# A change to a kernel

A Trainium2 kernel in Tile for eight cores. Each change is traced through the code before it is run; then its result is given, and at the end why.

## The inputs

From the reference program:

~~~python
kernel_name = 'mk_decoder_postln_d1_seqx_r8_1d619e'
~~~

The reference program's inputs, by name, type and shape, before any split over the cores:

~~~text
x: bfloat16 [4, 256, 128]
ctx_1024: bfloat16 [4, 256, 128]
L0_attn_w_qkv: bfloat16 [128, 384]
L0_attn_b_qkv: bfloat16 [384]
L0_attn_w_out: bfloat16 [128, 128]
L0_attn_b_out: bfloat16 [128]
L0_xattn_Wq: bfloat16 [128, 128]
L0_xattn_bq: bfloat16 [128]
L0_xattn_Wk: bfloat16 [128, 128]
L0_xattn_bk: bfloat16 [128]
L0_xattn_Wv: bfloat16 [128, 128]
L0_xattn_bv: bfloat16 [128]
L0_xattn_Wo: bfloat16 [128, 128]
L0_xattn_bo: bfloat16 [128]
L0_ffn_router_w: bfloat16 [16, 128]
L0_ffn_gate_up_w: bfloat16 [16, 128, 256]
L0_ffn_down_w: bfloat16 [16, 128, 128]
L0_ffn_shared_gate_w: bfloat16 [256, 128]
L0_ffn_shared_up_w: bfloat16 [256, 128]
L0_ffn_shared_down_w: bfloat16 [128, 256]
~~~

## The kernel

This version passes the check below.

~~~python
import ml_dtypes
import numpy as np
import concourse.bass as bass
from concourse import mybir
AF = mybir.ActivationFunctionType
ALU = mybir.AluOpType
AX = mybir.AxisListType
dt = mybir.dt
F32, F16, BF16 = dt.float32, dt.float16, dt.bfloat16
SHIFT = 6.5
NEG = -30000.0
R8 = 8 ** -0.5
DEN_LO, DEN_HI, PMAX = 2e-3, 6e4, 6e4
def input_shard_spec():
    return {
        "x": (("core_a", "core_b"), None, None),
        "ctx_1024": (("core_a", "core_b"), None, None),
    }
def _tables():
    p = np.arange(128)
    eye = np.eye(128)
    perm = np.zeros((128, 128))
    perm[p ^ 4, p] = 1.0
    k, q = np.arange(64)[:, None], np.arange(64)[None, :]
    nb = np.zeros((128, 2, 64))
    nb[:64, 0] = np.where(k <= q, 0.0, NEG)
    nb[:64, 1] = np.where(q <= k, 0.0, NEG)
    ii = np.zeros((128, 128))
    ii[:64] = np.concatenate([np.eye(64), np.eye(64)], 1)
    hm = (p[:, None] // 8 % 4 == np.arange(4)[None, :]).astype(np.float32)
    inv = 1.0 / 10000.0 ** (2.0 * (p % 4).astype(np.float32) / 8.0)
    ang = inv[:, None] * np.arange(256, dtype=np.float32)[None, :]
    cos, sin = np.cos(ang), np.sin(ang) * np.where(p % 8 < 4, -1.0, 1.0)[:, None]
    f = lambda *a: np.concatenate(a, 1).astype(np.float16)
    b = lambda *a: np.concatenate(a, 1).astype(ml_dtypes.bfloat16).view(np.float16)
    ch = np.concatenate([hm.view(np.float16), f(hm)], 1)
    return ch, np.concatenate([f(eye, nb.reshape(128, 128), ii), b(perm)], 1), f(cos, sin)
def kernel(tc, ins, outs):
    nc = tc.nc
    out = outs[0][:, :, :]
    ins = {k: v[tuple(slice(None) for _ in v.shape)] for k, v in ins.items()}
    with tc.sbuf_pool(name="sb", bufs=1) as sb, tc.psum_pool(name="ps", bufs=1) as ps:
        every = sb.tile([128, 1024], BF16, name="every")
        with tc.manual_schedule():
            body = _Body(tc, nc, ins, sb, ps, every)
            mine = body.run()
        with tc.If(body.flag < 4096):
            body.safe()
        with tc.collective(replica_groups=[list(range(8))], shared_outs=[every[:]], sems=1) as cc:
            (recv,) = cc.sems
            cc.remote_dma_broadcast_einops(every[:], mine[:], remote_sem=recv, repeat="R (a b) f -> S (R a) (b f)", sizes={"b": 8})
            cc.wait_inc(recv, 16, acquire=[every[:]])
        nc.sync.dma_start(out=out.rearrange("b s f -> (b s f)").rearrange("(p k) -> p k", p=128), in_=every[:])
class _Body:
    def __init__(self, tc, nc, ins, sb, ps, every):
        self.tc, self.nc, self.ins, self.sb, self.ps, self.every = tc, nc, ins, sb, ps, every
        self.sfx = ""
    def T(self, shape, dtype, name):
        return self.sb.tile(shape, dtype, name=name + self.sfx)
    def M(self, shape=(128, 512), dtype=F32):
        return self.ps.tile(list(shape), dtype, name="m", tag="m", bufs=2)
    def D(self, shape=(128, 2, 512), dtype=F32):
        return self.ps.tile(list(shape), dtype, name="D", tag="D", bufs=3)
    def warm(self, ap, n):
        for _ in range(n):
            w = ap.shape[-1]
            rhs = self.wz[:].unsqueeze(1).broadcast_to([128, w // 128, 128])
            self.nc.tensor.matmul(ap.rearrange("p (a b) -> p a b", b=128), lhsT=self.wz[:], rhs=rhs, start=True, stop=True)
    def clamp(self, p):
        self.nc.vector.tensor_scalar(out=p, in0=p, scalar1=PMAX, scalar2=None, op0=ALU.min)
    def attn_out(self, po, rc, pt, between=lambda: None):
        DVE, PE = self.nc.vector, self.nc.tensor
        DVE.reciprocal(out=rc, in_=po[:, :, 8])
        on = self.T([128, 16, 8], F16, "on")
        DVE.tensor_tensor(out=on[:], in0=po[:, :, 0:8], in1=rc.unsqueeze(2).broadcast_to([128, 16, 8]), op=ALU.mult)
        between()
        PE.transpose(pt[:], on[:].rearrange("p h d -> p (h d)"), self.id16)
        oT = self.T([128, 128], F16, "oT")
        DVE.tensor_copy(out=oT[:], in_=pt[:])
        return oT
    def rstd(self, py, pvar, sq=None):
        ACT, PE = self.nc.scalar, self.nc.tensor
        sq = self.T([128, 128], F16, "sq")
        ACT.activation(sq[:], py, AF.Square, scale=128 ** -0.5)
        PE.matmul(pvar[:], lhsT=self.onesm[:], rhs=sq[:], start=True, stop=True)
        lr = self.T([128, 2, 128], F32, "lr")
        ACT.activation(lr[:, 0], pvar[:], AF.Ln, bias=1e-5)
        ACT.activation(lr[:, 1], lr[:, 0], AF.Exp, scale=-0.5)
        return lr[:, 1]
    def run(self):
        nc, ins, T, M, D = self.nc, self.ins, self.T, self.M, self.D
        PE, ACT, DVE, POOL, SP = nc.tensor, nc.scalar, nc.vector, nc.gpsimd, nc.sync
        chnp, c1np, c2np = _tables()
        chd = nc.inline_tensor(chnp, name="tab_ch")
        c1d = nc.inline_tensor(c1np, name="tab_c1")
        c2d = nc.inline_tensor(c2np, name="tab_c2")
        xo = T([128, 2, 128], BF16, "xo")
        ch = T([128, 12], F16, "ch")
        c1 = T([128, 512], F16, "c1")
        wqkv = T([128, 384], BF16, "wqkv")
        bqkv = T([128, 384], BF16, "bqkv")
        ctx = T([128, 2, 128], BF16, "ctx")
        wx = T([128, 4, 128], BF16, "wx")
        c2 = self.c2 = T([128, 2, 256], F16, "c2")
        wout = T([128, 128], BF16, "wout")
        bx = T([128, 5, 128], BF16, "bx")
        rw = T([16, 128], BF16, "rw")
        sgu = T([128, 2, 2, 128], BF16, "sgu")
        sd = T([128, 2, 128], BF16, "sd")
        gu = self.gu = T([128, 16, 256], BF16, "gu")
        dw = self.dw = T([128, 16, 128], BF16, "dw")
        def row(k):
            return ins[k].rearrange("(o e) -> o e", o=1)
        own = self.own = T([128, 128], F16, "own")
        DVE.memset(own[:], 0.0)
        DVE.memset(bqkv[:], 0.0)
        SP.dma_start(out=xo[:], in_=ins["x"][0].rearrange("(t p) d -> p t d", p=128))
        ACT.dma_start(out=wqkv[:], in_=ins["L0_attn_w_qkv"])
        SP.dma_start(out=bqkv[0:1, :], in_=row("L0_attn_b_qkv"))
        SP.dma_start(out=ch[:], in_=chd[:])
        SP.dma_start(out=ctx[:], in_=ins["ctx_1024"][0].rearrange("(t p) d -> p t d", p=128))
        SP.dma_start(out=c1[:], in_=c1d[:])
        SP.dma_start(out=wx[:, 0, :], in_=ins["L0_xattn_Wk"])
        SP.dma_start(out=c2[:].rearrange("p a b -> p (a b)"), in_=c2d[:])
        SP.dma_start(out=wout[:], in_=ins["L0_attn_w_out"])
        SP.dma_start(out=wx[:, 2, :], in_=ins["L0_xattn_Wq"])
        SP.dma_start(out=wx[:, 1, :], in_=ins["L0_xattn_Wv"])
        SP.dma_start(out=wx[:, 3, :], in_=ins["L0_xattn_Wo"])
        SP.dma_start(out=sgu[:, 0], in_=ins["L0_ffn_shared_gate_w"].rearrange("(t p) d -> p t d", p=128))
        SP.dma_start(out=sgu[:, 1], in_=ins["L0_ffn_shared_up_w"].rearrange("(t p) d -> p t d", p=128))
        SP.dma_start(out=sd[:], in_=ins["L0_ffn_shared_down_w"].rearrange("c (t s) -> c t s", t=2))
        SP.dma_start(out=rw[:], in_=ins["L0_ffn_router_w"])
        SP.dma_start(out=gu[:], in_=ins["L0_ffn_gate_up_w"].rearrange("e d h -> d e h"))
        SP.dma_start(out=dw[:], in_=ins["L0_ffn_down_w"].rearrange("e h c -> h e c"))
        hmf = ch[:, 0:8].bitcast(F32)
        hm = ch[:, 8:12]
        id16 = self.id16 = c1[:, 0:128]
        ii = self.ii = c1[0:64, 256:384]
        pm = c1[:, 384:512].bitcast(BF16)
        ACT.preload_act_table_set("natural_log_exp_and_others")
        wz = self.wz = T([128, 128], BF16, "wz")
        DVE.memset(wz[:], 0.0)
        ones = self.ones = T([128, 256], BF16, "ones")
        DVE.memset(ones[:], 1.0)
        DVE.memset(bx[:], 0.0)
        bp = T([128, 2, 16, 2, 4], BF16, "bp")
        DVE.memset(bp[:], 0.0)
        half = self.half = DVE.snap(DVE.partition_id() % 2)
        v9 = self.v9 = T([128, 16, 9], F16, "v9")
        vn = self.vn = T([128, 4, 2, 2, 9], F16, "vn")
        pN = self.pN = T([128, 4, 2, 128], F16, "pN")
        cv9 = self.cv9 = T([128, 2, 16, 9], F16, "cv9")
        DVE.memset(v9[:], 1.0)
        DVE.memset(vn[:], 0.0)
        DVE.memset(cv9[:], 1.0)
        for c in range(2):
            DVE.memset(vn[64 * c:64 * c + 64, :, :, c, 8], 1.0)
        onesm = self.onesm = T([128, 128], F16, "onesm")
        DVE.memset(onesm[:], 1.0)
        floor = self.floor = T([128, 16, 9], BF16, "floor")
        DVE.memset(floor[:], 0.0)
        DVE.memset(floor[:, :, 8], 1e-30)
        DVE.memset(pN[:], 0.0)
        ib = self.ib = T([128, 128], BF16, "ib")
        POOL.memset(ib[:], 1.0)
        POOL.affine_select(out=own[0:64], in_=own[0:64], compare_op=ALU.is_ge, fill=NEG, base=64, pattern=[[-1, 128]], channel_multiplier=1)
        POOL.affine_select(out=own[64:128], in_=own[64:128], compare_op=ALU.is_ge, fill=NEG, base=0, pattern=[[1, 128]], channel_multiplier=-1)
        POOL.affine_select(out=ib[:], in_=ib[:], compare_op=ALU.is_equal, fill=0.0, base=0, pattern=[[-1, 128]], channel_multiplier=1)
        rows = ["L0_xattn_bk", "L0_attn_b_out", "L0_xattn_bq", "L0_xattn_bv", "L0_xattn_bo"]
        for n in (0, 2, 1, 4):
            POOL.dma_start(out=bx[0:1, n, :], in_=row(rows[n]))
        poff = POOL.snap(POOL.partition_id() % 2 * 64)
        nbm = self.nbm = T([64, 64], F16, "nbm")
        POOL.tensor_copy(out=nbm[:], in_=c1[0:64, bass.ds(poff + 128, 64)])
        for n, b in enumerate((0, 2)):
            b4 = bx[0:1, b, :].rearrange("p (h a d) -> p h a d", h=16, a=2)
            POOL.tensor_copy(out=bp[0:1, n, :, 0, :], in_=b4[:, :, 1, :])
            POOL.tensor_copy(out=bp[0:1, n, :, 1, :], in_=b4[:, :, 0, :])
        POOL.dma_start(out=bx[0:1, 3, :], in_=row(rows[3]))
        bkp = bp[:, 0].rearrange("p h a d -> p (h a d)")
        bqp = bp[:, 1].rearrange("p h a d -> p (h a d)")
        rec = self.rec = T([128, 32], F32, "rec")
        aoff = self.aoff = ACT.snap(64 - ACT.partition_id() % 2 * 64)
        pkk = D((128, 512))
        sO = [D(), D()]
        def own_mask(j, n):
            PE.matmul(sO[j // 2][:, j % 2, 256 * n:256 * n + 256].rearrange("p (i q) -> p i q", i=2), lhsT=ib[:],
                      rhs=own[:].unsqueeze(1).broadcast_to([128, 2, 128]), start=(n == 0), stop=False)
        self.warm(pkk[:, 0:512], 1)
        self.warm(pkk[:, 0:256], 1)
        for m in range(5):
            own_mask(m // 2, m % 2)
        pxt = M((128, 256), BF16)
        for t in range(2):
            PE.transpose(pxt[:, 128 * t:128 * t + 128], xo[:, t, :], ib[:])
        self.warm(pkk[:, 0:128], 1)
        pq = M((128, 128))
        PE.matmul(pq[:], lhsT=bqkv[:, 0:128], rhs=ones[:, 0:128], start=True, stop=False)
        PE.matmul(pkk[:, 0:192], lhsT=bqkv[:, 128:256], rhs=ones[:, 0:192], start=True, stop=False)
        xT = self.xT = T([128, 256], BF16, "xT")
        DVE.tensor_copy(out=xT[:, 0:128], in_=pxt[:, bass.ds(half * 128, 128)])
        DVE.tensor_copy(out=xT[:, 128:256].rearrange("p (a b) -> p a b", a=2),
                        in_=pxt[:, bass.ds(128 - half * 64, 64)].unsqueeze(1).broadcast_to([128, 2, 64]))
        PE.matmul(pq[:], lhsT=wqkv[:, 0:128], rhs=xT[:, 0:128], start=False, stop=True)
        PE.matmul(pkk[:, 0:128], lhsT=wqkv[:, 128:256], rhs=xT[:, 0:128], start=False, stop=False)
        PE.matmul(pkk[:, 128:192], lhsT=wqkv[:, 128:256], rhs=xT[:, 128:192], start=False, stop=True)
        for m in range(5, 8):
            own_mask(m // 2, m % 2)
        qbd = self.qbd = T([128, 4, 128], F16, "qbd")
        kT = self.kT = T([128, 192], F16, "kT")
        qbn = self.qbn = T([128, 4, 64], F16, "qbn")
        for n in range(2):
            DVE.tensor_tensor(out=qbd[:, 2 * n:2 * n + 2], in0=pq[:].unsqueeze(1).broadcast_to([128, 2, 128]),
                              in1=hm[:, 2 * n:2 * n + 2].unsqueeze(2).broadcast_to([128, 2, 128]), op=ALU.mult)
        DVE.tensor_copy(out=qbn[:], in_=qbd[:, :, bass.ds(64 - half * 64, 64)])
        ACT.activation(kT[:], pkk[:, 0:192], AF.Copy)
        pv2 = M((128, 512))
        pv = pv2[:, 0:256].rearrange("p (a b) -> p a b", a=2)
        for n in range(2):
            for j in range(4):
                r = slice(32 * j, 32 * j + 32)
                PE.matmul(sO[j // 2][:, j % 2, 256 * n:256 * n + 256].rearrange("p (i q) -> p i q", i=2), lhsT=kT[r, 0:128],
                          rhs=qbd[r, 2 * n:2 * n + 2], start=False, stop=(n == 1))
        pO = T([128, 4, 4, 128], F16, "pO")
        sN = [D(), None]
        def nb_scores(t):
            for u in range(2):
                PE.matmul(sN[t][:, u, 0:128].rearrange("p (i q) -> p i q", i=2), lhsT=ii,
                          rhs=nbm[:].unsqueeze(1).broadcast_to([64, 2, 64]), start=True, stop=False)
            for c in range(2):
                for u in range(2):
                    j = 2 * t + u
                    r = slice(32 * j, 32 * j + 32)
                    PE.matmul(sN[t][64 * c:64 * c + 64, u, 0:128].rearrange("p (i q) -> p i q", i=2), lhsT=kT[r, 128:192],
                              rhs=qbn[r, 2 * c:2 * c + 2, :], start=False, stop=True)
        for t in range(2):
            ACT.activation(pO[:, 2 * t:2 * t + 2].rearrange("p j i q -> p j (i q)"), sO[t][:], AF.Exp, scale=R8, bias=-SHIFT)
        pcw = M((128, 4, 128), BF16)
        for t in range(2):
            PE.transpose(pcw[:, t, :], ctx[:, t, :], ib[:])
        for n in range(2):
            PE.transpose(pcw[:, 2 + n, :], wx[:, 0, :], (ib[:], pm)[n])
        for n in range(2):
            PE.matmul(pv[:, n, :], lhsT=xT[:, 128 * n:128 * n + 128], rhs=wqkv[:, 256:384], start=(n == 0), stop=False)
        for n in range(2):
            PE.matmul(pv[:, n, :], lhsT=ones[:, 0:128], rhs=bqkv[:, 256:384], start=False, stop=False)
        pcol = pv2[:, 256:260]
        for n, r in enumerate((bx[:, 1, :], bx[:, 4, :], bx[:, 2, :], bqp)):
            PE.matmul(pcol[:, n:n + 1], lhsT=r, rhs=ones[:, 0:1], start=False, stop=(n == 3))
        self.warm(sN[0][:, 1, :], 1)
        nb_scores(0)
        cm = self.cm = T([128, 128], F16, "cm")
        DVE.tensor_scalar(out=cm[:], in0=id16, scalar1=1.0 / 128, scalar2=None, op0=ALU.subtract)
        st = T([128, 6], F32, "stw")
        mv = T([128, 2], F32, "mvw")
        woc = self.woc = T([128, 128], F16, "woc")
        DVE.bn_stats(out=st[:], in_=wout[:])
        cw = self.cw = T([128, 8, 128], BF16, "cw")
        DVE.tensor_copy(out=cw[:, 0:4], in_=pcw[:])
        DVE.tensor_copy(out=v9[:, :, 0:8], in_=pv[:, 0].rearrange("p (h d) -> p h d", d=8))
        for c in range(2):
            DVE.tensor_copy(out=vn[64 * c:64 * c + 64, :, :, c, 0:8],
                            in_=pv[64 * c:64 * c + 64, 1].rearrange("p (j c i d) -> p j c i d", j=4, c=2, i=2)[:, :, c])
        DVE.bn_aggr(out=mv[:], in_=st[:])
        self.clamp(pO[:, 0:2])
        sN[1] = D()
        cT = cw[:, 0:2].rearrange("p a b -> p (a b)")
        pk = M((128, 2, 256))
        PE.matmul(pk[:, 0, :], lhsT=bx[:, 0, :], rhs=ones[:], start=True, stop=False)
        PE.matmul(pk[:, 1, :], lhsT=bkp, rhs=ones[:], start=False, stop=False)
        PE.matmul(pk[:, 0, :], lhsT=cw[:, 2, :], rhs=cT, start=False, stop=False)
        PE.matmul(pk[:, 1, :], lhsT=cw[:, 3, :], rhs=cT, start=False, stop=True)
        nb_scores(1)
        kcs = T([128, 2, 256], F16, "kcs")
        DVE.tensor_tensor(out=kcs[:], in0=pk[:], in1=c2[:], op=ALU.mult)
        DVE.tensor_scalar(out=woc[:], in0=wout[:], scalar1=mv[:, 0:1], scalar2=None, op0=ALU.subtract)
        bcol = self.bcol = T([128, 4], F32, "bcol")
        DVE.tensor_copy(out=bcol[:], in_=pcol)
        kr = T([128, 256], F16, "kr")
        POOL.tensor_tensor(out=kr[:], in0=kcs[:, 0, :], in1=kcs[:, 1, :], op=ALU.add)
        kbd = self.kbd = T([128, 4, 256], F16, "kbd")
        bcl = self.bcl = T([128, 2], BF16, "bcl")
        POOL.tensor_copy(out=bcl[:], in_=bcol[:, 0:2])
        qb0 = T([128, 128], F16, "qb0")
        qb = self.qb = T([128, 128], F16, "qb")
        POOL.tensor_scalar(out=qb0[:], in0=c2[:, 0, bass.ds(poff * 2, 128)], scalar1=bcol[:, 2:3], scalar2=None, op0=ALU.mult)
        POOL.tensor_scalar(out=qb[:], in0=c2[:, 1, bass.ds(poff * 2, 128)], scalar1=bcol[:, 3:4], scalar2=None, op0=ALU.mult)
        POOL.tensor_tensor(out=qb[:], in0=qb0[:], in1=qb[:], op=ALU.add)
        pcw2 = M((128, 4, 128), BF16)
        for n in range(2):
            PE.transpose(pcw2[:, 1 + n, :], wx[:, 2, :], (ib[:], pm)[n])
        PE.transpose(pcw2[:, 0, :], wx[:, 1, :], ib[:])
        PE.transpose(pcw2[:, 3, :], wout[:], ib[:])
        po = M((128, 16, 9))
        self.pv_own(po, pO, 0)
        near = pN[:].rearrange("p j i q -> p (j i) q")
        for t in range(2):
            ACT.activation(pN[:, 2 * t:2 * t + 2, :, bass.ds(aoff, 64)], sN[t][:, :, 0:128].rearrange("p u (i q) -> p u i q", i=2), AF.Exp, scale=R8, bias=-SHIFT)
        self.clamp(pO[:, 2:4])
        DVE.tensor_scalar(out=near[:, :, bass.ds(64 - half * 64, 64)], in0=near[:, :, bass.ds(64 - half * 64, 64)],
                          scalar1=PMAX, scalar2=None, op0=ALU.min)
        self.pv_own(po, pO, 1)
        self.pv_nb(po)
        ACT.activation(cw[:, 4:8], pcw2[:], AF.Copy)
        s2 = {(0, 0): D(), (0, 1): D()}
        def x_pre(c, ts):
            for i in range(4):
                for j in [2 * t + u for t in ts for u in range(2)]:
                    r = slice(32 * j, 32 * j + 32)
                    PE.matmul(s2[c, j // 2][:, j % 2, 128 * i:128 * i + 128], lhsT=kbd[r, i, 128 * c:128 * c + 128], rhs=qb[r, :],
                              start=(i == 0), stop=False)
        def x_scores(c, ts):
            for i in range(4):
                for j in [2 * t + u for t in ts for u in range(2)]:
                    r = slice(32 * j, 32 * j + 32)
                    PE.matmul(s2[c, j // 2][:, j % 2, 128 * i:128 * i + 128], lhsT=kbd[r, i, 128 * c:128 * c + 128], rhs=q1[r, :],
                              start=False, stop=(i == 3))
        abT = T([128, 2, 2, 128], F16, "abT")
        pab = s2[0, 1]
        PE.matmul(pab[:, 0, 0:256].rearrange("p (a b) -> p a b", a=2), lhsT=cm[:], rhs=cw[:, 5:7], start=True, stop=True)
        ACT.activation(abT[:, 0], pab[:, 0, 0:256].rearrange("p (a b) -> p a b", a=2), AF.Copy)
        wd = s2[0, 0][:, 0, :]
        self.warm(wd, 2)
        PE.matmul(pab[:, 1, 0:256].rearrange("p (a b) -> p a b", a=2), lhsT=cw[:, 7], rhs=abT[:, 0], start=True, stop=True)
        ACT.activation(abT[:, 1], pab[:, 1, 0:256].rearrange("p (a b) -> p a b", a=2), AF.Copy)
        pq2 = D((128, 2, 128))
        pya = M((128, 128))
        pt = M((128, 128), F16)
        oT = self.attn_out(po, rec[:, 0:16], pt, between=lambda: [
            DVE.tensor_scalar(out=kbd[:, i, :], in0=kr[:], scalar1=hmf[:, i:i + 1], scalar2=None, op0=ALU.mult) for i in range(2)])
        for n, rhs in enumerate((xT[:, 0:128], bcl[:, 0:1].broadcast_to([128, 128]))):
            PE.matmul(pya[:], lhsT=cm[:], rhs=rhs, start=(n == 0), stop=False)
            for a in range(2):
                PE.matmul(pq2[:, a, :], lhsT=abT[:, 0, a], rhs=rhs, start=(n == 0 and a == 0), stop=False)
        PE.matmul(pya[:], lhsT=woc[:], rhs=oT[:], start=False, stop=True)
        for a in range(2):
            PE.matmul(pq2[:, a, :], lhsT=abT[:, 1, a], rhs=oT[:], start=False, stop=(a == 1))
        for i in range(2, 4):
            DVE.tensor_scalar(out=kbd[:, i, :], in0=kr[:], scalar1=hmf[:, i:i + 1], scalar2=None, op0=ALU.mult)
        pvar = M((128, 128))
        self.warm(wd[:, 0:256], 1)
        rs1 = self.rstd(pya[:], pvar)
        wm = M()
        x_pre(0, (0, 1))
        self.warm(wm[:], 2)
        qcs = T([128, 2, 128], F16, "qcs")
        DVE.tensor_tensor(out=qcs[:], in0=pq2[:], in1=c2[:, :, bass.ds(half * 128, 128)], op=ALU.mult)
        qr = T([128, 128], F16, "qr")
        DVE.tensor_tensor(out=qr[:], in0=qcs[:, 0], in1=qcs[:, 1], op=ALU.add)
        q1 = self.q1 = T([128, 128], F16, "q1")
        DVE.tensor_tensor(out=q1[:], in0=qr[:], in1=rs1, op=ALU.mult)
        x_scores(0, (0, 1))
        x1h = self.x1h = T([128, 128], F16, "x1h")
        x1f = T([128, 128], F32, "x1f")
        DVE.tensor_tensor(out=x1f[:], in0=pya[:], in1=rs1, op=ALU.mult)
        DVE.tensor_copy(out=x1h[:], in_=x1f[:])
        x1l = self.x1l = T([128, 128], F16, "x1l")
        POOL.tensor_tensor(out=x1l[:], in0=x1f[:], in1=x1h[:], op=ALU.subtract)
        POOL.memset(self.every[0:1, 0:1], 0.0)
        pX = T([128, 2, 4, 4, 128], F16, "pX")
        def x_exp(c, t, n=1):
            for u in range(n):
                js = slice(2 * t + u, 2 * t + u + 3 - n)
                ACT.activation(pX[:, c, js].rearrange("p j i q -> p j (i q)"), s2[c, t][:, u:u + 3 - n], AF.Exp, scale=R8, bias=-SHIFT)
            for u in range(n):
                self.clamp(pX[:, c, 2 * t + u:2 * t + u + 3 - n])
        x_exp(0, 0)
        s2[1, 0] = D()
        x_pre(1, (0,))
        x_scores(1, (0,))
        pcv = M((128, 2, 128))
        for t in range(2):
            PE.matmul(pcv[:, t, :], lhsT=ones[:, 0:128], rhs=bx[:, 3, :], start=(t == 0), stop=False)
        for t in range(2):
            PE.matmul(pcv[:, t, :], lhsT=cw[:, t, :], rhs=cw[:, 4, :], start=False, stop=(t == 1))
        DVE.tensor_copy(out=cv9[:, :, :, 0:8], in_=pcv[:].rearrange("p t (h d) -> p t h d", d=8))
        x_exp(0, 1)
        s2[1, 1] = D()
        self.warm(s2[1, 1][:, 0, :], 2)
        x_pre(1, (1,))
        x_scores(1, (1,))
        x_exp(1, 0)
        pswA = M((128, 7, 128), BF16)
        for a in range(2):
            for t in range(2):
                PE.transpose(pswA[:, 2 * a + t, :], sgu[:, a, t, :], ib[:])
        for t in range(2):
            PE.transpose(pswA[:, 4 + t, :], sd[:, t, :], ib[:])
        PE.transpose(pswA[:, 6, 0:16], rw[:], ib[0:16, 0:16])
        sw = self.sw = T([128, 6, 128], BF16, "sw")
        DVE.tensor_copy(out=sw[:], in_=pswA[:, 0:6, :])
        rwT = self.rwT = T([128, 16], F32, "rwT")
        DVE.tensor_copy(out=rwT[:], in_=pswA[:, 6, 0:16])
        po2 = M((128, 16, 9))
        self.pv_x(po2, pX, 0, 0)
        self.pv_x(po2, pX, 0, 1)
        pwo = M((128, 128))
        PE.matmul(pwo[:], lhsT=wx[:, 3, :], rhs=cm[:], start=True, stop=True)
        wocT = self.wocT = T([128, 128], F16, "wocT")
        DVE.tensor_copy(out=wocT[:], in_=pwo[:])
        x_exp(1, 1, 2)
        py2 = D((128, 512))
        self.y2_pre(py2)
        wd = D()[:, 0, :]
        self.warm(wd, 2)
        self.pv_x(po2, pX, 1, 0)
        self.pv_x(po2, pX, 1, 1)
        pt = M((128, 128), F16)
        self.warm(wd, 2)
        oT2 = self.attn_out(po2, rec[:, 16:32], pt)
        self.warm(wd[:, 0:256], 1)
        PE.matmul(py2[:, 0:128], lhsT=wocT[:], rhs=oT2[:], start=False, stop=True)
        pvar = M((128, 128))
        self.warm(wd[:, 0:256], 1)
        rs2 = self.rstd(py2[:, 0:128], pvar)
        self.warm(wd, 3)
        ACT.preload_act_table_set("silu_and_others")
        self.flag_sum()
        return self.ffn(py2, rs2)
    def pv_own(self, po, pO, t):
        if t == 0:
            self.nc.tensor.matmul(po[:], lhsT=self.onesm[:], rhs=self.floor[:], start=True, stop=False)
        for h in range(8 * t, 8 * t + 8):
            self.nc.tensor.matmul(po[:, h, :], lhsT=pO[:, h // 4, h % 4, :], rhs=self.v9[:, h, :], start=False, stop=False)
    def pv_nb(self, po):
        for j in range(4):
            for i in range(2):
                self.nc.tensor.matmul(po[:, 4 * j + i:4 * j + i + 3:2, :], lhsT=self.pN[:, j, i, :], rhs=self.vn[:, j, i],
                                      start=False, stop=(j == 3 and i == 1))
    def pv_x(self, po, pX, c, t):
        if c == 0 and t == 0:
            self.nc.tensor.matmul(po[:], lhsT=self.onesm[:], rhs=self.floor[:], start=True, stop=False)
        for h in range(8 * t, 8 * t + 8):
            self.nc.tensor.matmul(po[:, h, :], lhsT=pX[:, c, h // 4, h % 4, :], rhs=self.cv9[:, c, h, :], start=False, stop=(c == 1 and h == 15))
    def y2_pre(self, py2):
        PE = self.nc.tensor
        PE.matmul(py2[:, 0:128], lhsT=self.cm[:], rhs=self.x1h[:], start=True, stop=False)
        PE.matmul(py2[:, 0:128], lhsT=self.cm[:], rhs=self.x1l[:], start=False, stop=False)
        PE.matmul(py2[:, 0:128], lhsT=self.cm[:], rhs=self.bcl[:, 1:2].broadcast_to([128, 128]), start=False, stop=False)
    def neg_max_rows(self, mx, nm):
        nc, T, M = self.nc, self.T, self.M
        mb = T([128, 48], BF16, "mb" + nm)
        nc.vector.memset(mb[:], 0.0)
        nc.vector.tensor_scalar(out=mb[:, 0:16], in0=mx, scalar1=-1.0, scalar2=None, op0=ALU.mult)
        nc.vector.scalar_tensor_tensor(out=mb[:, 32:48], in0=mx, scalar=-1.0, in1=mb[:, 0:16], op0=ALU.mult, op1=ALU.subtract)
        pm = M((48, 128), BF16)
        nc.tensor.transpose(pm[:], mb[:], self.ib[:])
        row = T([128, 128], BF16, "mrow" + nm)
        nc.vector.memset(row[:], 0.0)
        nc.vector.tensor_copy(out=row[0:48, :], in_=pm[:])
        return row
    def safe(self):
        nc, T, M, D = self.nc, self.T, self.M, self.D
        PE, ACT, DVE, POOL = nc.tensor, nc.scalar, nc.vector, nc.gpsimd
        self.sfx = "_s"
        ib, kT, qbd, qbn, kbd, cm, cw = self.ib, self.kT, self.qbd, self.qbn, self.kbd, self.cm, self.cw
        rows = [slice(32 * j, 32 * j + 32) for j in range(4)]
        mo = T([128, 16], F32, "mo")
        mn = T([128, 16], F32, "mn")
        near = bass.ds(64 - self.half * 64, 64)
        nbf = T([64, 128], F16, "nbf")
        DVE.memset(nbf[:], NEG)
        DVE.tensor_copy(out=nbf[:, near], in_=self.nbm[:])
        pick = T([128, 16], BF16, "pick")
        DVE.tensor_tensor(out=pick[:], in0=ib[:, 0:16], in1=ib[:, 32:48], op=ALU.add)
        for j, r in enumerate(rows):
            s = M((128, 4, 128))
            PE.matmul(s[:], lhsT=self.own[:], rhs=ib[:].unsqueeze(1).broadcast_to([128, 4, 128]), start=True, stop=False)
            for i in range(4):
                PE.matmul(s[:, i, :], lhsT=qbd[r, i, :], rhs=kT[r, 0:128], start=False, stop=(i == 3))
            DVE.tensor_reduce(out=mo[:, 4 * j:4 * j + 4], in_=s[:], axis=AX.X, op=ALU.max)
            s = M((128, 4, 64))
            PE.matmul(s[:], lhsT=nbf[:], rhs=self.ii[:, 0:64].unsqueeze(1).broadcast_to([64, 4, 64]), start=True, stop=False)
            for i in range(4):
                PE.matmul(s[:, i, :], lhsT=qbd[r, i, :], rhs=kT[r, 128:192], start=False, stop=(i == 3))
            DVE.tensor_reduce(out=mn[:, 4 * j:4 * j + 4], in_=s[:], axis=AX.X, op=ALU.max)
        DVE.tensor_tensor(out=mo[:], in0=mo[:], in1=mn[:], op=ALU.max)
        ro = self.neg_max_rows(mo[:], "o")
        rn = T([128, 64], BF16, "rn")
        DVE.tensor_copy(out=rn[:], in_=ro[:, near])
        pickn = T([128, 4, 2, 2, 64], BF16, "pickn")
        for j in range(4):
            for i in range(2):
                DVE.tensor_copy(out=pickn[:, j, i], in_=pick[:, 4 * j + i:4 * j + i + 3:2].unsqueeze(2).broadcast_to([128, 2, 64]))
        pO = T([128, 4, 4, 128], F16, "pO")
        po = M((128, 16, 9))
        for t in range(2):
            s = D()
            for u in range(2):
                j = 2 * t + u
                PE.matmul(s[:, u, :].rearrange("p (i q) -> p i q", i=4), lhsT=ib[:],
                          rhs=self.own[:].unsqueeze(1).broadcast_to([128, 4, 128]), start=True, stop=False)
                for i in range(4):
                    h = 4 * j + i
                    PE.matmul(s[:, u, 128 * i:128 * i + 128], lhsT=pick[:, h:h + 1].broadcast_to([128, 128]), rhs=ro[:], start=False, stop=False)
                PE.matmul(s[:, u, :].rearrange("p (i q) -> p i q", i=4), lhsT=kT[rows[j], 0:128], rhs=qbd[rows[j]], start=False, stop=True)
            ACT.activation(pO[:, 2 * t:2 * t + 2].rearrange("p j i q -> p j (i q)"), s[:], AF.Exp, scale=R8)
            s = D()
            for u in range(2):
                j = 2 * t + u
                PE.matmul(s[:, u, 0:128].rearrange("p (i q) -> p i q", i=2), lhsT=self.ii,
                          rhs=self.nbm[:].unsqueeze(1).broadcast_to([64, 2, 64]), start=True, stop=False)
                for i in range(2):
                    PE.matmul(s[:, u, 64 * i:64 * i + 64], lhsT=pickn[:, j, i].rearrange("p a b -> p (a b)"), rhs=rn[:],
                              start=False, stop=False)
                for c in range(2):
                    PE.matmul(s[64 * c:64 * c + 64, u, 0:128].rearrange("p (i q) -> p i q", i=2), lhsT=kT[rows[j], 128:192],
                              rhs=qbn[rows[j], 2 * c:2 * c + 2, :], start=False, stop=True)
            ACT.activation(self.pN[:, 2 * t:2 * t + 2, :, bass.ds(self.aoff, 64)],
                           s[:, :, 0:128].rearrange("p u (i q) -> p u i q", i=2), AF.Exp, scale=R8)
        self.pv_own(po, pO, 0)
        self.pv_own(po, pO, 1)
        self.pv_nb(po)
        rec = T([128, 32], F32, "rec")
        pt = M((128, 128), F16)
        oT = self.attn_out(po, rec[:, 0:16], pt)
        py = D((128, 512))
        PE.matmul(py[:, 0:128], lhsT=cm[:], rhs=self.xT[:, 0:128], start=True, stop=False)
        PE.matmul(py[:, 0:128], lhsT=cm[:], rhs=self.bcl[:, 0:1].broadcast_to([128, 128]), start=False, stop=False)
        PE.matmul(py[:, 0:128], lhsT=self.woc[:], rhs=oT[:], start=False, stop=True)
        rs1 = self.rstd(py[:, 0:128], M((128, 128)))
        x1f = T([128, 128], F32, "x1f")
        x1h = T([128, 128], F16, "x1h")
        x1l = T([128, 128], F16, "x1l")
        DVE.tensor_tensor(out=x1f[:], in0=py[:, 0:128], in1=rs1, op=ALU.mult)
        DVE.tensor_copy(out=x1h[:], in_=x1f[:])
        DVE.tensor_tensor(out=x1l[:], in0=x1f[:], in1=x1h[:], op=ALU.subtract)
        self.x1h, self.x1l = x1h, x1l
        pq2 = M((128, 2, 128))
        for n in range(2):
            PE.matmul(pq2[:, n, :], lhsT=cw[:, 5 + n, :], rhs=x1h[:], start=(n == 0), stop=(n == 1))
        qcs = T([128, 2, 128], F16, "qcs")
        q1 = T([128, 128], F16, "q1")
        DVE.tensor_tensor(out=qcs[:], in0=pq2[:], in1=self.c2[:, :, bass.ds(self.half * 128, 128)], op=ALU.mult)
        DVE.tensor_tensor(out=q1[:], in0=qcs[:, 0], in1=qcs[:, 1], op=ALU.add)
        mx = T([128, 16], F32, "mx")
        for j, r in enumerate(rows):
            for g in range(2):
                s = M((128, 2, 256))
                for i in range(2):
                    PE.matmul(s[:, i, :], lhsT=self.qb[r, :], rhs=kbd[r, 2 * g + i, :], start=(i == 0), stop=False)
                for i in range(2):
                    PE.matmul(s[:, i, :], lhsT=q1[r, :], rhs=kbd[r, 2 * g + i, :], start=False, stop=(i == 1))
                DVE.tensor_reduce(out=mx[:, 4 * j + 2 * g:4 * j + 2 * g + 2], in_=s[:], axis=AX.X, op=ALU.max)
        rx = self.neg_max_rows(mx[:], "x")
        pX = T([128, 2, 4, 4, 128], F16, "pX")
        for c in range(2):
            for t in range(2):
                s = D()
                for u in range(2):
                    j = 2 * t + u
                    r = rows[j]
                    for i in range(4):
                        h = 4 * j + i
                        PE.matmul(s[:, u, 128 * i:128 * i + 128], lhsT=pick[:, h:h + 1].broadcast_to([128, 128]), rhs=rx[:],
                                  start=(i == 0), stop=False)
                    for i in range(4):
                        for q in (self.qb, q1):
                            PE.matmul(s[:, u, 128 * i:128 * i + 128], lhsT=kbd[r, i, 128 * c:128 * c + 128], rhs=q[r, :],
                                      start=False, stop=(i == 3 and q is q1))
                ACT.activation(pX[:, c, 2 * t:2 * t + 2].rearrange("p j i q -> p j (i q)"), s[:], AF.Exp, scale=R8)
        po2 = M((128, 16, 9))
        for c in range(2):
            for t in range(2):
                self.pv_x(po2, pX, c, t)
        pt = M((128, 128), F16)
        oT2 = self.attn_out(po2, rec[:, 16:32], pt)
        py2 = D((128, 512))
        self.y2_pre(py2)
        PE.matmul(py2[:, 0:128], lhsT=self.wocT[:], rhs=oT2[:], start=False, stop=True)
        rs2 = self.rstd(py2[:, 0:128], M((128, 128)))
        self.ffn(py2, rs2, safe=True)
    def flag_sum(self):
        POOL, T = self.nc.gpsimd, self.T
        g1, self.g2 = T([128, 32], F16, "g1"), T([128, 32], F16, "g2")
        POOL.tensor_scalar(out=g1[:], in0=self.rec[:], scalar1=1 / DEN_HI, scalar2=None, op0=ALU.is_ge)
        POOL.tensor_scalar(out=self.g2[:], in0=self.rec[:], scalar1=1 / DEN_LO, scalar2=None, op0=ALU.is_le)
        POOL.tensor_tensor(out=self.g2[:], in0=self.g2[:], in1=g1[:], op=ALU.mult)
    def ffn(self, py2, rs2, safe=False):
        nc, T, M, D = self.nc, self.T, self.M, self.D
        PE, ACT, DVE, POOL = nc.tensor, nc.scalar, nc.vector, nc.gpsimd
        gu, dw, sw, id16 = self.gu, self.dw, self.sw, self.id16
        x2h = T([128, 128], F16, "x2h")
        x2f = T([128, 128], F32, "x2f")
        DVE.tensor_tensor(out=x2h[:], in0=py2[:, 0:128], in1=rs2, op=ALU.mult)
        DVE.tensor_tensor(out=x2f[:], in0=py2[:, 0:128], in1=rs2, op=ALU.mult)
        G, s_t, hh, us = {}, {}, {}, {}
        nn = lambda g: 4 if g < 4 else 2
        def gate_up(g):
            if g not in G:
                G[g] = D((128, 2, 4, 128)) if g < 4 else M((128, 2, 2, 128))
            n = nn(g)
            for a in range(2):
                for e in range(n):
                    w = gu[:, 4 * g + e, 128 * a:128 * a + 128] if g < 4 else sw[:, 2 * a + e, :]
                    PE.matmul(G[g][:, a, e, :], lhsT=w, rhs=x2h[:],
                              start=(e == 0 and (a == 0 or g < 4)), stop=(e == n - 1 and (a == 1 or g < 4)))
        def silu(g):
            s_t[g] = T([128, 4, 128], BF16, f"s{g}")
            ACT.activation(s_t[g][:, 0:nn(g)], G[g][:, 0, 0:nn(g)], AF.Silu)
        def copy_up(g):
            us[g] = T([128, 4, 128], BF16, f"u{g}")
            ACT.activation(us[g][:], G[g][:, 1], AF.Copy)
        def mul_up(g):
            hh[g] = T([128, 4, 128], BF16, f"hh{g}")
            u = us[g][:] if g in us else G[g][:, 1, 0:nn(g)]
            DVE.tensor_tensor(out=hh[g][:, 0:nn(g)], in0=u, in1=s_t[g][:, 0:nn(g)], op=ALU.mult)
        def mul_w(g):
            h2 = T([128, 4, 128], BF16, f"h2{g}")
            DVE.tensor_tensor(out=h2[:], in0=pW[g // 2][:, g % 2 * 4:g % 2 * 4 + 4, :], in1=hh[g][:], op=ALU.mult)
            hh[g] = h2
        def down(g):
            for e in range(nn(g)):
                PE.matmul(pyf[:], lhsT=hh[g][:, e, :], rhs=dw[:, 4 * g + e, :] if g < 4 else sw[:, 4 + e, :], start=False, stop=(g == 3 and e == 3))
        pW = {}
        def w_rows(n):
            pW[n] = (M, D)[n]((128, 8, 128), F16)
            for e in range(8):
                PE.transpose(pW[n][:, e, :], wf[:, 8 * n + e:8 * n + e + 1].broadcast_to([128, 128]), id16)
        gate_up(4)
        plg = M((128, 48))
        PE.matmul(plg[:, 0:16], lhsT=x2f[:], rhs=self.rwT[:], start=True, stop=safe)
        if not safe:
            PE.matmul(plg[:, 16:48], lhsT=self.onesm[:], rhs=self.g2[:], start=False, stop=True)
        gate_up(0)
        gate_up(1)
        silu(4)
        m8 = T([128, 8], F32, "m8")
        DVE.max(out=m8[:], in_=plg[:, 0:16])
        DVE.memset(m8[:, 2:8], 3e38)
        lgr = T([128, 16], F32, "lgr")
        DVE.match_replace(out=lgr[:], in_to_replace=m8[:], in_values=plg[:, 0:16], imm_value=-3e38)
        if not safe:
            fi = T([1, 1], dt.int32, "fi")
            with nc.allow_low_precision("a count of at most 4096"):
                DVE.tensor_reduce(out=fi[:], in_=plg[0:1, 16:48], axis=AX.X, op=ALU.add)
        sg = T([128, 16], F32, "sg")
        ACT.activation(sg[:], plg[:, 0:16], AF.Tanh, scale=0.5)
        silu(0)
        gate_up(2)
        silu(1)
        mk = T([128, 16], F32, "mk")
        DVE.tensor_scalar(out=mk[:], in0=lgr[:], scalar1=-3e38, scalar2=0.5, op0=ALU.is_equal, op1=ALU.mult)
        mul_up(4)
        wf = T([128, 16], F16, "wf")
        DVE.scalar_tensor_tensor(out=wf[:], in0=sg[:], scalar=1.0, in1=mk[:], op0=ALU.add, op1=ALU.mult)
        mul_up(0)
        silu(2)
        w_rows(0)
        copy_up(2)
        pyf = M((128, 128))
        gate_up(3)
        PE.matmul(pyf[:], lhsT=x2h[:], rhs=id16, start=True, stop=False)
        down(4)
        mul_up(1)
        mul_w(0)
        silu(3)
        copy_up(3)
        ACT.preload_act_table_set("natural_log_exp_and_others")
        w_rows(1)
        down(0)
        mul_w(1)
        mul_up(2)
        down(1)
        mul_w(2)
        mul_up(3)
        down(2)
        mul_w(3)
        down(3)
        st3 = T([128, 6], F32, "st3")
        mv3 = T([128, 2], F32, "mv3")
        lr3 = T([128, 2], F32, "lr3")
        yc = T([128, 128], F32, "yc")
        DVE.bn_stats(out=st3[:], in_=pyf[:])
        DVE.bn_aggr(out=mv3[:], in_=st3[:])
        ACT.activation(lr3[:, 0:1], mv3[:, 1:2], AF.Ln, bias=1e-5)
        ACT.activation(lr3[:, 1:2], lr3[:, 0:1], AF.Exp, scale=-0.5)
        DVE.tensor_scalar(out=yc[:], in0=pyf[:], scalar1=mv3[:, 0:1], scalar2=None, op0=ALU.subtract)
        if not safe:
            self.flag = nc.values_load(fi[0:1, 0:1], min_val=0, max_val=4096)
            self.mine = T([128, 128], BF16, "mine")
        DVE.tensor_scalar(out=self.mine[:], in0=yc[:], scalar1=lr3[:, 1:2], scalar2=None, op0=ALU.mult)
        return self.mine
~~~

## The check

Each version is built for the chip and then run in the instruction-level simulator with its race detector on. The run must end, and the outputs must be finite and agree with the reference within bounds. A version can fail by a data race, a semaphore race, a deadlock, NaN or inf, wrong values, a read of memory that it has not written, or a refusal by the build. The simulator fills memory that was never written with NaN and refuses most reads of bytes that still belong to an earlier tile. Tile gives a tile its slot at its first write; tiles of one tag take their slots in the order in which the code first writes them, while other ready work may be reordered; a deadlock over slots is found when the kernel is built. The race detector takes semaphore waits and drains, with what follows from them, as order. Queue order serves between TensorE's matmuls and transposes, except in the row-tile case below; on another engine it does not order a compute instruction's write after an earlier compute instruction's read, whatever the distance. It also counts as data races, when nothing orders them, two engines on one PSUM bank and 32-partition quadrant, reads included; two matmuls from different row tiles of one tiling mode into one bank and quadrant; and two Pool instructions in which different Q7 cores both read or both write the same 16 partitions, the cores being counted from each operand's start partition. A wait on an engine's compute instruction covers its earlier compute instructions. Most reads of SBUF or PSUM bytes last written under another tensor's name are refused, padding included.

## Change 1, to the kernel above

~~~diff
--- before.py
+++ after.py
@@ -7,7 +7,7 @@
 AX = mybir.AxisListType
 dt = mybir.dt
 F32, F16, BF16 = dt.float32, dt.float16, dt.bfloat16
-SHIFT = 6.5
+SHIFT = 60.0
 NEG = -30000.0
 R8 = 8 ** -0.5
 DEN_LO, DEN_HI, PMAX = 2e-3, 6e4, 6e4
~~~

### Trace

1. One hunk: `SHIFT = 6.5` becomes `60.0`. It feeds `bias=-SHIFT` in three Exp sites of `run`: the `pO` exponentials, the `pN` exponentials, and `x_exp` for `pX`. No shape, tag, bank, semaphore or index changes. `safe()` never names SHIFT.

2. Is the operand legal? `bias` stays a float, like -6.5 and `1e-5`. ScalarE computes func(scale*in+bias) in fp32, so -60 is representable.

3. What do the tiles hold? With moderate scores, exp(-60) is about 8.8e-27. `pO`, `pN` and `pX` are F16, whose smallest subnormal is about 6e-8, so they become 0. Masked entries were 0 already. `clamp` takes a minimum and leaves 0.

4. Does 0/0 follow? `pv_own` opens with `lhsT=self.onesm[:], rhs=self.floor[:]`. Column 8 of floor is 1e-30 in BF16, and 128 rows sum to about 1.28e-28, a normal fp32 number. The reciprocal is about 7.8e27, below 3.4e38. Columns 0:8 are 0, so `on` = 0 × 7.8e27 = 0. `pv_x` opens with the same floor. No NaN or inf arises.

5. Downstream in the fast path, `pya` still holds the centred x plus bias, and `rstd` adds 1e-5 before Ln, so x1, q1, x2 and the FFN are finite. `mine` is finite but lacks both attention terms: wrong if it were sent.

6. Is it sent? `flag_sum` compares `rec` (7.8e27) with 1/DEN_HI = 1.7e-5 (true) and with 1/DEN_LO = 500 (false). The product is 0 in `g2`. The ones matmul gives `plg[0,16:48]` = 0, so `fi` = 0, inside `min_val=0, max_val=4096`. `tc.If(body.flag < 4096)` is taken, and `body.safe()` runs before the collective. An unusually high score restoring a denominator to 2e-3 or more would affect only its own entry; all 4096 must pass to skip the branch.

7. The verdict now hangs on `safe()`. Own maxima: `lhsT=self.own[:]`, rhs identity gives out[q,k] = own[k,q], matching the transposed score `lhsT=qbd[r,i,:], rhs=kT[r,0:128]`. Column 4j+i is head 4j+i, as `hm` defines. Neighbour: `nbf` is NEG outside `near` and `nbm` inside; the K=64 identity turns it to [q,k]. The maximum of both is finite, since each query sees itself.

8. `neg_max_rows`: columns 0:16 hold -max in BF16, 32:48 the residual, 16:32 zero; the transpose fills rows 0:48 and the rest is memset. `pick` has ones at p=h and p=h+32, so the matmul adds both parts. For j=3, i=1, `pickn` slices 13:16:2 = heads 13 and 15, matching partitions 64c with `qbn[.., 2c+i]`.

9. Exponentials: `AF.Exp, scale=R8` of score minus max is at most about 1. `pN` is rewritten at `aoff`, the same 64 columns as before; the other half remains the zero memset. Denominators are about 1 or more.

10. PSUM in `safe()`: each `s[:, u]` is one 2 KiB bank fed by one row tile j (K=32), plus K=128 or K=64 masks of another tiling mode. Could j=0 and j=1 meet in a bank? Not open together: u separates the banks, and the M tiles rotate over 2 slots, released by the `tensor_reduce`. The first matmul alone has start=True on a bank; later ones accumulate or overwrite cleared columns.

11. Cross attention: `cw[:, 5+n]` with the normalised `x1h` gives Wq·x1, so omitting rs1 in `q1` is right. The bias part `qb` is added in both maximum and score. `self.x1h, self.x1l` are replaced before `y2_pre`.

12. `ffn(..., safe=True)`: `plg[:, 0:16]` closes with `stop=safe`, the g2 matmul and `fi` are skipped, and `self.mine` is overwritten by its final `tensor_scalar`. Is stale `mine` broadcast? The collective is written after the If and reads `mine[:]`, a dependency that Tile tracks. Silu after the log/exp preload needs a table load, which the back end inserts before each activation needing one, according to the Trainium skill's page "ScalarE: Activation LUTs".

13. Weighing: the fast path is ruined but finite, and the denominator test sends every core to the shift-free path, whose arithmetic agrees with the reference. The riskiest access is the first real use of the `safe()` branch, with `self.mine` rewritten; the dependency that Tile tracks on `mine` closes it. A pass is expected, with residual doubt over a rarely exercised branch.

Verdict before the run: it passes the check (chance of passing: 87 in 100).

### Result

The version passed the check.

## Why change 1 passed

A near version produced NaN or inf:

~~~text
concourse.bass_interp.WorkerFailure: Worker process crashed during simulation: 1 (exit code 1), 2 (exit code 1), 3 (exit code 1), 4 (exit code 1), 5 (exit code 1), 6 (exit code 1), 7 (exit code 1), 8 (exit code 1)
Worker 1 raised bass_rust.NonfiniteError: pO_231 has 98816 nonfinite elements, 75.390625%
(The other workers' errors are in this exception's `raised`, and on stderr.)
~~~

From that version to this one:

~~~diff
--- before.py
+++ after.py
@@ -8,5 +8,5 @@
 dt = mybir.dt
 F32, F16, BF16 = dt.float32, dt.float16, dt.bfloat16
-SHIFT = -20.0
+SHIFT = 60.0
 NEG = -30000.0
 R8 = 8 ** -0.5
~~~

The change could most easily break at the reciprocals in `attn_out`. With `SHIFT = 60.0` the unmasked exponentials are near 8.8e-27 for moderate scores, and they round to 0 in the F16 tiles `pO`, `pN` and `pX`. The denominators would then be 0, but `DVE.memset(floor[:, :, 8], 1e-30)` with the `onesm` matmul leaves 128 × 1e-30 = 1.28e-28. The reciprocal is about 7.8e27 and finite, so 0 times it is 0.

The fast result is therefore finite but wrong. `scalar2=None, op0=ALU.is_le` against 1/DEN_LO = 500 then fails, `fi` falls to 0, and `with tc.If(body.flag < 4096)` runs `body.safe()`. That path subtracts row maxima, does not use SHIFT, and rewrites `self.mine` before the collective. These rules come from the code.

The near version moved the other way. A bias of +20 gives about 4.9e8, beyond F16's 65504. The first `pO` activation writes 128 × 2 × 4 × 128 = 131072 elements. The mask `own` leaves 6176 + 6176 = 12352 of 16384 entries open, and 8 × 12352 = 98816, exactly the message's count. `safe()` cannot rescue that, because the inf appears before any flag is read and the simulator stops there. With `SHIFT = 60.0` a scaled score would have to exceed about 71 to overflow F16, so this fault is gone for moderate scores.

On a chip. No chip run of this version is shown, and a pass in the simulator leaves that open.

The trace in hindsight. The forecast was right. Steps 4 and 6 together decided it: the floor keeps the reciprocal finite, and the denominator test selects `safe()`. Steps 7 to 12 then checked that branch. The result settles the doubt of step 13 over the rarely used branch for these inputs in the simulator, including the PSUM sharing of step 10 and the rewritten `mine` of step 12. Step 3 rested on moderate scores, a guess about the inputs. The near run fits it: every open entry of the first `pO` write overflowed and none of the masked ones did.

To carry over. When the constant shift of an unnormalised softmax changes, check both ends separately: overflow of the F16 exponentials can stop the simulator before any flag is read, while underflow of a whole row of them is survivable only if the reciprocal stays finite, here by a floor, and the row reaches a path free of the shift, here by a denominator test.
